# A change to a kernel

A Trainium2 kernel in raw Bass. Each change is traced through the code before it is run; then its result is given, and at the end why.

## The inputs

The reference program's inputs, by name, type and shape:

~~~text
x: float32 [64, 128, 256]
adj: int32 [64, 128, 128]
L0_gnn_ln1_g: float32 [256]
L0_gnn_ln1_b: float32 [256]
L0_gnn_ln2_g: float32 [256]
L0_gnn_ln2_b: float32 [256]
L0_gnn_wq: float32 [256, 256]
L0_gnn_bq: float32 [256]
L0_gnn_wk: float32 [256, 256]
L0_gnn_bk: float32 [256]
L0_gnn_wv: float32 [256, 256]
L0_gnn_bv: float32 [256]
L0_gnn_wo: float32 [256, 256]
L0_gnn_bo: float32 [256]
L0_gnn_w1: float32 [256, 1024]
L0_gnn_b1: float32 [1024]
L0_gnn_w2: float32 [1024, 256]
L0_gnn_b2: float32 [256]
L1_gnn_Wq: float32 [256, 256]
L1_gnn_Wk: float32 [256, 256]
L1_gnn_Wv: float32 [256, 256]
L1_gnn_Wo: float32 [256, 256]
L1_gnn_bo: float32 [256]
L1_gnn_gamma: float32 [256]
L1_gnn_beta: float32 [256]
~~~

## The kernel

This version passes the check below. Parts that the changes do not touch are left out, as marked.

~~~python
import concourse.bass as bass
from concourse import mybir
from contextlib import ExitStack
GRAPHS, NODES, D = 64, 128, 256
HEADS = 8
HD = D // HEADS
HIDDEN = 4 * D
PER = 4
GROUPS = GRAPHS // PER + 1
TOK = PER * NODES
KT = D // 128
HT = HIDDEN // 128
HPT = 128 // HD
# ... lines 14 to 20 left out
def size(g):
    return 2 if isinstance(g, int) and g in (0, GROUPS - 1) else PER
def pairs(g):
    return range(size(g) // 2)
def graph0(g):
    return 0 if isinstance(g, int) and g == 0 else PER * g - 2
def pair0(g):
    return 0 if isinstance(g, int) and g == 0 else 2 * g - 1
def ln0(g):
    return 0 if isinstance(g, int) and g == 0 else 13 * g - 6
def ln_end(g):
    return ln0(g) + 3 * size(g) + 1
def is_last(g):
    return isinstance(g, int) and g == GROUPS - 1
def toks(g):
    return slice(0, NODES * size(g))
def of_pair(q):
    return slice(2 * q, 2 * q + 2)
def build(nc, x, adj, ln1_g, ln1_b, ln2_g, ln2_b, wq, bq, wk, bk, wv, bv, wo, bo, w1, b1, w2, b2,
# ... lines 40 to 42 left out
    def group_of(t, inner, g):
        if isinstance(g, int) and g == 0:
            return t[0:2].rearrange(f"b {inner} -> n b {inner[-1]}")
        if isinstance(g, int) and g == GROUPS - 1:
            return t[GRAPHS - 2:GRAPHS].rearrange(f"b {inner} -> n b {inner[-1]}")
        return t[2:GRAPHS - 2].rearrange(f"(g b) {inner} -> g n b {inner[-1]}", b=PER)[g - 1]
    with ExitStack() as ctx:
        def sb(name, shape, dt=f32):
# ... lines 51 to 87 left out
        p_s = sb("p_s", [128, HPT, 4, NODES])
        neg_max = sb("neg_max", [128, HPT, 4])
        psum = sb("psum", [128, HPT, 4])
        rsum = sb("rsum", [128, HPT, 4])
        pT = sb("pT", [128, HPT, 4, NODES])
# ... lines 93 to 101 left out
        vo = sb("vo", [128, PER, D])
        p1 = sb("p1", [128, PER, NODES])
# ... lines 104 to 108 left out
        own = {"x2": xs[:, 0:2, :], "y": xs[:, 2:4, :], "x2T_f": qT, "x2T": nxT, "tT": kT, "vo": x_bo,
               "p1": adj_s, "p1T": bias0}
        usual = {"x2": x2, "y": y, "x2T_f": x2T_f, "x2T": x2T, "tT": tT, "vo": vo, "p1": p1, "p1T": p1T}
        def home(n, g):
            return (own if is_last(g) else usual)[n]
# ... lines 114 to 117 left out
        raw = {"wk": x1[:, 0:KT, :], "wq": x1[:, KT:2 * KT, :], "wv": square(pen1[:, :, :]),
               "wq1": x2[:, 0:KT, :], "wk1": x2[:, KT:2 * KT, :],
               "wv1": square(p1[:, :, :]), "wo1": square(p1T[:, :, :])}
        raw["wo"] = kT[:, :, 2 * NODES:]
        w1_raw = (flat(x2T_f[:, :, :]), flat(tT[:, :, :]))
        w2_raw = (y[:, :, :], vo[:, :, :])
        l1_T = {"wq1": x1_b2[:, 0:KT, :], "wk1": x1_b2[:, KT:2 * KT, :], "wv1": x2[:, 0:KT, :]}
        bv_cols = x1[:, KT, :].rearrange("p (t n) -> p t n", t=KT)
        lns = {n: dict(stats=sb(f"stats{n}", [128, PER, 6]), mv=sb(f"mv{n}", [128, PER, 2]),
                       ve=sb(f"ve{n}", [128, PER]), rstd=sb(f"rstd{n}", [128, PER])) for n in (1, 2, 3, 4)}
        def ln_of(n, g):
            return lns[4 if n == 3 and is_last(g) else n]
        bank = [ctx.enter_context(nc.psum_tensor(f"bank{i}", [128, 512], f32)) for i in range(8)]
        av_bank, wo_bank = 0, 1
        up_bank = (4, 5, 6, 7)
# ... lines 133 to 144 stand in the diff
        w_load = {n: sem(f"{n}_load") for n in ("wk", "wq", "wv", "wo", "w1", "w2", "l1")}
        vec_load, row_load, bo_load = sem("vec_load"), sem("row_load"), sem("bo_load")
        x0_load, x_load = sem("x0_load"), sem("x_load")
        adj_load = sem("adj_load")
# ... lines 149 to 165 left out
        act_k, act_q, act_v = sem("act_k"), sem("act_q"), sem("act_v")
        act_p, act_pT = sem("act_p"), sem("act_pT")
# ... lines 168 to 171 left out
        act_t, act_vo = sem("act_t"), sem("act_vo")
        act_p1, act_p1T = sem("act_p1"), sem("act_p1T")
        ln_dve = {n: sem(f"ln{n}_dve") for n in (1, 2, 3)}
# ... lines 175 to 181 left out
        dve_t, dve_vo = sem("dve_t"), sem("dve_vo")
        dve_s1, dve_r1 = sem("dve_s1"), sem("dve_r1")
        dve_y = sem("dve_y")
# ... lines 185 to 196 left out
        def _(sp):
            def load_x(g):
                if not (isinstance(g, int) and g <= 1):
                    sp.wait_ge(ln_dve[1], ln0(g))
# ... lines 201 to 235 left out
            with sp.Fori(4, GROUPS - 1) as g:
# ... lines 237 to 239 left out
            load_adj(GROUPS - 1)
            load_x(GROUPS - 1)
            for g in range(GROUPS - 4, GROUPS - 2):
                store(g)
            sp.wait_ge(dve_out, PER)
            sp.dma_start(group_of(out, "n d", GROUPS - 2), y[:, :, :]).then_inc(out_store, 16)
            for b in range(2):
                sp.wait_ge(dve_out, PER + b + 1)
                sp.dma_start(out[GRAPHS - 2 + b], home("y", GROUPS - 1)[:, b, :]).then_inc(out_store, 16)
            sp.wait_ge(out_store, 16 * (GROUPS + 1))
        @block.tensor
        def _(pe):
# ... lines 252 to 316 left out
            def norm_transpose(g):
                if isinstance(g, int) and g == 1:
                    pe.wait_ge(act_v, 1)
                    pe.wait_ge(dve_shift, 8)
                pe.wait_ge(ln_dve[1], ln_end(g))
# ... lines 322 to 325 left out
            def project_k(g, m):
                if isinstance(g, int) and g <= 2:
# ... lines 328 to 330 left out
                    elif g == 2:
                        pe.wait_ge(dve_lo, SPLIT["vo1"])
                if m == 1 and not (isinstance(g, int) and g <= 1):
                    pe.wait_ge(act_v, pair0(g) + 1)
# ... lines 335 to 338 left out
            def project_q(g, m, B=False):
                if m == 0:
                    pe.wait_ge(act_k, 2 * g + 1)
                elif B:
# ... lines 343 to 353 left out
                                   t == 0, t == KT - 1)
                last.then_inc(pe_v, 1)
            def scores(g, q):
                if q == 0:
# ... lines 358 to 363 stand in the diff
                    b, t = 2 * q + place // 2, place % 2
                    for r in range(HPT):
                        part = slice(HD * r, HD * r + HD)
                        last = mm(bank[r][:, nodes(place)], qT[part, t, nodes(b)], kT[part, t, nodes(b)],
                                  start=True, stop=True, tile_position=(HD * r, 0))
                last.then_inc(pe_s, 1)
            def p_transpose(g, q):
                for r in range(HPT):
                    pe.wait_ge(dve_p, 4 * (pair0(g) + q) + r + 1)
# ... lines 373 to 379 stand in the diff
                for place in range(4):
                    b, t = 2 * q + place // 2, place % 2
                    for r in range(HPT):
                        last = mm(bank[av_bank][HD * r:HD * r + HD, nodes(place)], v[:, b, HPT * t + r, :],
                                  pT[:, r, place, :], start=True, stop=True, tile_position=(0, HD * r))
                last.then_inc(pe_av, 1)
            def out_project(g, q):
                if isinstance(g, int) and g == 0:
                    pe.wait_ge(dve_wo, 1)
                pe.wait_ge(dve_attn, pair0(g) + q + 1)
                for b in range(2):
                    for t in range(KT):
                        last = mm3(bank[wo_bank][:, row(b)], both(avT, ALL, 2 * b + t), both(wo_p, ALL, t),
# ... lines 393 to 398 stand in the diff
                    pe.wait_ge(act_t, g)
                pe.wait_ge(ln_dve[2], ln_end(g))
                for t in range(KT):
                    for b in range(size(g)):
                        last = tr(bank[at("n2", g)[t]][:, nodes(b)], nx[:, b, 128 * t:128 * t + 128], ident[:, :])
                    last.then_inc(pe_n2T, 1)
            def mlp_up(g, j, A):
                if j == 0:
                    pe.wait_ge(dve_n2T, 2 * g + 2)
# ... lines 408 to 421 stand in the diff
                    last = mm3(bank[at("up", g)[j % 4]][:, toks(g)], both(w1_p, ALL, t, nodes(j)), both(n2T, ALL, t, toks(g)),
                               t == 0, t == KT - 1)
                last.then_inc(pe_up, 1)
            def mlp_down(g, q):
                if q == 0:
                    pe.wait_ge(dve_h, HT * g + 5)
                for b in (2 * q, 2 * q + 1):
                    for j in range(HT):
                        if b == 0:
                            pe.wait_ge(dve_h, HT * g + j + 1)
                        last = mm3(bank[at("down", g)[q]][:, row(b)], both(hT, ALL, j, nodes(b)), both(w2_p, ALL, j),
                                   j == 0, j == HT - 1)
                last.then_inc(pe_down, 1)
            def x2_transpose(g):
                pe.wait_ge(dve_x2, pair0(g) + size(g) // 2)
                for t in range(KT):
                    for b in range(size(g)):
                        last = tr(bank[at("x2", g)[t]][:, nodes(b)], home("x2", g)[:, b, 128 * t:128 * t + 128], ident[:, :])
                    last.then_inc(pe_x2T, 1)
            def t_project(g):
                pe.wait_ge(dve_x2T, 2 * g + 2)
                for m in range(KT):
                    for t in range(KT):
                        last = mm3(bank[at("t", g)[m]][:, toks(g)], both(qk1_p, ALL, t, nodes(m)),
                                   both(home("x2T", g), ALL, t, toks(g)),
                                   t == 0, t == KT - 1)
                    last.then_inc(pe_t, 1)
            def scores1(g, P):
# ... lines 450 to 453 left out
                for b in range(size(g)):
                    for t in range(KT):
                        last = mm(bank[at("s1", g)][:, nodes(b)], home("tT", g)[:, t, nodes(b)], home("x2T_f", g)[:, t, nodes(b)],
                                  start=(t == 0), stop=(t == KT - 1))
                last.then_inc(pe_s1, 1)
            def vo_project(g, q, A):
                if isinstance(g, int) and g == 0:
                    pe.wait_ge(dve_lo, SPLIT["vo1"])
                if A:
                    pe.wait_ge(dve_n2T, 2 * g + 3 + q)
                for b in (2 * q, 2 * q + 1):
                    for t in range(KT):
# ... lines 466 to 487 stand in the diff
                    pe.wait_ge(dve_lo, SPLIT["w1"])
                for j in range(4):
                    if first and j == 3:
                        pe.wait_ge(dve_lo, SPLIT["qk1"])
# ... lines 492 to 501 stand in the diff
                    mlp_up(gb, 6, A)
                if A:
                    out_project(ga, 0)
                if B:
                    mlp_up(gb, 7, A)
                if A2:
# ... lines 508 to 516 left out
                if A2:
# ... lines 518 to 520 left out
                if A2:
                    attend(ga, 1)
# ... lines 523 to 526 left out
                if A2:
# ... lines 528 to 535 left out
                if A:
                    n2_transpose(ga, P, B)
                if B:
                    scores1(gb, P)
                if P:
                    scores(gp, 0)
# ... lines 542 to 560 stand in the diff
                mlp_up(gb, 7, True)
                mlp_down(gb, 0)
                n2_transpose(ga, False, False)
                mlp_down(gb, 1)
                for j in range(4):
                    mlp_up(ga, j, False)
                x2_transpose(gb)
                for j in range(4, HT):
                    mlp_up(ga, j, False)
                t_project(gb)
                scores1(gb, False)
                vo_project(gb, 0, False)
                mlp_down(ga, 0)
                p1_transpose(gb)
                x2_transpose(ga)
                vo_project(gb, 1, False)
                t_project(ga)
                attend1(gb)
                scores1(ga, False)
                vo_project(ga, 0, False)
                p1_transpose(ga)
                attend1(ga)
# ... lines 583 to 605 left out
            attend(0, 0)
# ... lines 607 to 610 left out
            n2_transpose(0, False, False)
            project_q(1, 0)
            project_q(1, 1)
            scores(1, 0)
# ... lines 615 to 626 stand in the diff
            for n, src, k in vectors[:4]:
                act.dma_start(vec_rows[first_col[n]:first_col[n] + k, :], src.rearrange("(t p) -> t p", p=128)).then_inc(vec_load, 16)
            def identity(dst, src, **kw):
                return run(dst, src, ACT.Identity, **kw)
            def high(n, w, gain=None):
                act.wait_ge(w_load[n], 16)
                for t in range(KT):
                    last = run(w[0][:, t, :], raw[n][:, t, :], ACT.Copy, scale=gain[:, t:t + 1])
# ... lines 635 to 657 left out
            def k_copy(g, t):
                act.wait_ge(pe_k, 2 * g + t + 1)
                if t == 0:
                    act.wait_ge(pe_s, pair0(g))
# ... lines 662 to 665 left out
            def v_copy(g, q):
                act.wait_ge(pe_v, pair0(g) + q + 1)
                act.wait_ge(pe_av, pair0(g) - 1 if q == 0 and not (isinstance(g, int) and g < 2) else pair0(g))
                identity(v[:, of_pair(q), :, :],
                         bank[v_bank[q]][:, :].rearrange("p (b h d) -> p b h d", b=2, h=HEADS)).then_inc(act_v, 1)
            def exps(g, q, r):
                act.wait_ge(dve_s, 4 * (pair0(g) + q) + r + 1)
                for place in range(4):
                    last = run(bank[r][:, NODES * place:NODES * place + NODES], p_s[:, r, place, :], ACT.Exp, scale=-1.0,
                               bias=neg_max[:, r, place:place + 1], accum_out=psum[:, r, place:place + 1])
                last.then_inc(act_p, 1)
            def pT_copy(g, q, r):
                act.wait_ge(pe_pT, 4 * (pair0(g) + q) + r + 1)
                run(pT[:, r, :, :], bank[r][:, :].rearrange("p (h n) -> p h n", h=4), ACT.Identity).then_inc(act_pT, 1)
# ... lines 680 to 682 left out
            def attn_high(g, q):
                act.wait_ge(pe_av, pair0(g) + q + 1)
                act.wait_ge(pe_wo, pair0(g) + q)
                identity(avT[0][:, :, :], bank[av_bank][:, :].rearrange("p (h n) -> p h n", h=4)).then_inc(act_attn, 1)
            def n2T_copy(g):
                for t in range(KT):
                    act.wait_ge(pe_n2T, 2 * g + t + 1)
                    identity(n2T[0][:, t, toks(g)], bank[at("n2", g)[t]][:, toks(g)]).then_inc(act_n2T, 1)
            def gelu(g, j):
                act.wait_ge(pe_up, HT * g + j + 1)
                h = bank[at("up", g)[j % 4]][:, toks(g)]
                run(h, h, ACT.Gelu, bias=cols["b1"][:, j:j + 1]).then_inc(act_h, 1)
                act.wait_ge(act_h, HT * g + j + 1)
                act.wait_ge(pe_down, pair0(g))
                identity(hT[0][:, j, toks(g)], h).then_inc(act_h_hi, 1)
            def x2T_copy(g):
                for t in range(KT):
                    act.wait_ge(pe_x2T, 2 * g + t + 1)
                    identity(home("x2T_f", g)[:, t, toks(g)], bank[at("x2", g)[t]][:, toks(g)]).then_inc(act_x2T, 1)
            def x2T_high(g):
                for t in range(KT):
                    act.wait_ge(act_x2T, 2 * g + t + 1)
                    identity(home("x2T", g)[0][:, t, toks(g)], home("x2T_f", g)[:, t, toks(g)]).then_inc(act_x2T_hi, 1)
            def t_copy(g):
                act.wait_ge(pe_t, 2 * g + 1)
                run(home("tT", g)[:, 0, toks(g)], bank[at("t", g)[0]][:, toks(g)], ACT.Identity).then_inc(act_t, 1)
            def exps1(g):
                act.wait_ge(dve_s1, g + 1)
                act.wait_ge(dve_r1, g)
                for b in range(size(g)):
                    p = home("p1", g)[:, b, :]
                    run(p, p, ACT.Exp, scale=-1.0, bias=neg_max1[:, b:b + 1],
                        accum_out=sum1[:, b:b + 1]).then_inc(act_p1, 1)
            def vo_copy(g, q=0):
                act.wait_ge(pe_vo, pair0(g) + q + 1)
                run(home("vo", g)[:, of_pair(q), :], bank[at("vo", g)[q]][:, :].rearrange("p (b d) -> p b d", b=2), ACT.Identity).then_inc(act_vo, 1)
            def p1T_copy(g):
# ... lines 720 to 727 stand in the diff
                    gelu(gb, 0)
                    gelu(gb, 1)
# ... lines 730 to 735 stand in the diff
                if A:
                    attn_high(ga, 0)
                if B:
                    for j in range(5, HT):
                        gelu(gb, j)
                    run(probe[:, :], minus_half[:, 0:1], ACT.Exp)
                if isinstance(gb, int) and gb == 0:
                    layer1_high(1)
                if A2:
                    for r in range(HPT):
                        exps(ga, 1, r)
                if P:
                    nxT_copy(gp)
                if A2:
# ... lines 750 to 753 left out
                if A2:
# ... lines 755 to 761 left out
                if B:
                    t_copy(gb)
                if P:
                    q_copy(gp, 0)
# ... lines 766 to 790 stand in the diff
                for j in range(5, HT):
                    gelu(gb, j)
                n2T_copy(ga)
                for j in range(4):
                    gelu(ga, j)
                x2T_copy(gb)
                x2T_high(gb)
                for j in range(4, HT):
                    gelu(ga, j)
                t_copy(gb)
                run(probe[:, :], minus_half[:, 0:1], ACT.Exp)
                exps1(gb)
                p1T_copy(gb)
                x2T_copy(ga)
                x2T_high(ga)
                vo_copy(gb, 1)
                t_copy(ga)
                exps1(ga)
                vo_copy(ga)
                p1T_copy(ga)
# ... lines 811 to 824 left out
            exps(0, 0, 0)
            v_copy(0, 0)
            for r in range(1, HPT):
                exps(0, 0, r)
# ... lines 829 to 841 left out
            exps(1, 0, 0)
            exps(1, 0, 1)
            v_copy(1, 0)
            v_copy(1, 1)
# ... lines 846 to 857 stand in the diff
            V.memset(minus_half[:, :], -0.5).then_inc(dve_half, 1)
            def low(dst, src, hi, gain=None):
                if gain is None:
                    return V.tensor_tensor(dst, src, hi.bitcast(f32), ALU.subtract)
                return V.scalar_tensor_tensor(out=dst, in0=src, scalar=gain, in1=hi.bitcast(f32),
                                              op0=ALU.mult, op1=ALU.subtract)
            def shifts_kq():
                dve.wait_ge(pe_shift, 1)
                V.tensor_tensor(cols["bk"], bank[2][:, 0:KT], cols["bk"], ALU.add).then_inc(dve_shift, 1)
                V.tensor_tensor(cols["bq"], bank[2][:, KT:2 * KT], cols["bq"], ALU.add).then_inc(dve_shift, 1)
                dve.wait_ge(dve_shift, 3)
                V.tensor_scalar(cols["bq"], cols["bq"], SCALE0, None, ALU.mult).then_inc(dve_shift, 1)
            def shift_v():
                dve.wait_ge(pe_shift, 2)
                V.tensor_tensor(cols["bv"], bank[5][:, 0:KT], cols["bv"], ALU.add).then_inc(dve_shift, 1)
                dve.wait_ge(dve_shift, 5)
                dve.wait_ge(dve_lo, SPLIT["wq"])
                V.tensor_copy(bv_cols, cols["bv"][:, :, None].to_broadcast([128, KT, 128])).then_inc(dve_shift, 1)
            def shift_bo():
                dve.wait_ge(pe_shift, 3)
                dve.wait_ge(bo_load, 16)
                V.tensor_tensor(rows["bo"][:, :], bank[4][:, 0:D], rows["bo"][:, :], ALU.add).then_inc(dve_shift, 1)
            def shifts_up():
                dve.wait_ge(pe_shift, 4)
                V.tensor_tensor(cols["b1"], bank[7][:, 0:HT], cols["b1"], ALU.add).then_inc(dve_shift, 1)
            def low_weight(n, w, gain):
                dve.wait_ge(act_hi, SPLIT[n])
                for t in range(KT):
                    last = low(w[1][:, t, :], raw[n][:, t, :], w[0][:, t, :], gain[:, t:t + 1])
# ... lines 887 to 897 left out
            def l1_copy(i, n):
                dve.wait_ge(pe_l1, 1 + i)
                V.tensor_copy(l1_T[n], bank[l1_bank[i]][:, :].rearrange("p (c d) -> p c d", c=KT)).then_inc(dve_l1, 1)
# ... lines 901 to 904 left out
            def sums(n, g, src, graphs):
                for b in graphs:
                    V.bn_stats(ln_of(n, g)["stats"][:, b, :], src[:, b, :]).then_inc(ln_dve[n], 1)
            def moments(n, g):
                t, s, k = ln_of(n, g), ln_dve[n], size(g)
                dve.wait_ge(s, ln0(g) + k)
                dve.sem_inc(stand_dve, 1)
                for b in range(k):
                    V.bn_aggr(t["mv"][:, b, :], t["stats"][:, b, :]).then_inc(s, 1)
                dve.wait_ge(s, ln0(g) + 2 * k)
                dve.wait_ge(ln_pool[n], g)
                V.tensor_scalar(t["ve"][:, 0:k], t["mv"][:, 0:k, 1], EPS, None, ALU.add).then_inc(s, 1)
            def normed(n, g, src, dst):
                t, s = ln_of(n, g), ln_dve[n]
                dve.wait_ge(ln_pool[n], g + 1)
                dve.sem_inc(stand_dve, 1)
                for b in range(size(g)):
                    V.tensor_scalar(dst[:, b, :], src[:, b, :], t["mv"][:, b, 0:1], t["rstd"][:, b:b + 1],
                                    ALU.subtract, ALU.mult).then_inc(s, 1)
            def x_of(g):
                return x_bo if isinstance(g, int) and g == 0 else xs
            def sums1(g):
                if isinstance(g, int) and g == 0:
# ... lines 928 to 931 left out
            def norm1(g):
                if not (isinstance(g, int) and g < 2):
# ... lines 934 to 939 left out
            def biased(g, q, r):
                dve.wait_ge(pe_s, pair0(g) + q + 1)
                if q == 0 and r == 0:
                    dve.wait_ge(pool_bias, g + 1)
                dve.sem_inc(stand_dve, 1)
                for place in range(4):
                    last = V.tensor_tensor_reduce(
                        p_s[:, r, place, :], bank[r][:, NODES * place:NODES * place + NODES],
                        bias0[:, 2 * q + place // 2, :], -1.0, -3.0 * MASKED, ALU.add, ALU.min, neg_max[:, r, place:place + 1])
                last.then_inc(dve_s, 1)
            def divided(g, q, r):
                count = 4 * (pair0(g) + q) + r + 1
                dve.wait_ge(act_p, count)
                V.reciprocal(rsum[:, r, :], psum[:, r, :]).then_inc(dve_r, 1)
                dve.wait_ge(dve_r, count)
                V.tensor_tensor(p_s[:, r, :, :], bank[r][:, :].rearrange("p (h n) -> p h n", h=4),
                                rsum[:, r, :, None].to_broadcast([128, 4, NODES]), ALU.mult).then_inc(dve_p, 1)
            def pT_copy(g, q, r):
                dve.wait_ge(pe_pT, 4 * (pair0(g) + q) + r + 1)
                V.tensor_copy(pT[:, r, :, :], bank[r][:, :].rearrange("p (h n) -> p h n", h=4)).then_inc(dve_pT, 1)
# ... lines 960 to 962 left out
            def attn_low(g, q):
                dve.wait_ge(act_attn, pair0(g) + q + 1)
                low(avT[1][:, :, :], bank[av_bank][:, :].rearrange("p (h n) -> p h n", h=4),
                    avT[0][:, :, :]).then_inc(dve_attn, 1)
            def residual1(g, q, B):
                dve.wait_ge(pe_wo, pair0(g) + q + 1)
# ... lines 969 to 972 left out
                V.tensor_tensor(x1[:, of_pair(q), :], bank[wo_bank][:, :].rearrange("p (b d) -> p b d", b=2),
                                x_bo[:, of_pair(q), :], ALU.add).then_inc(dve_x1, 1)
            def sums2(g, q):
                dve.wait_ge(dve_x1, pair0(g) + q + 1)
# ... lines 977 to 980 left out
            def n2T_low(g):
                for t in range(KT):
                    dve.wait_ge(act_n2T, 2 * g + t + 1)
                    low(n2T[1][:, t, toks(g)], bank[at("n2", g)[t]][:, toks(g)], n2T[0][:, t, toks(g)]).then_inc(dve_n2T, 1)
            def h_low(g, j):
                dve.wait_ge(act_h_hi, HT * g + j + 1)
                low(hT[1][:, j, toks(g)], bank[at("up", g)[j % 4]][:, toks(g)], hT[0][:, j, toks(g)]).then_inc(dve_h, 1)
            def residual2(g, q):
                dve.wait_ge(pe_down, pair0(g) + q + 1)
                if q == 0:
                    dve.wait_ge(pool_x1b, g + 1)
                    if not is_last(g):
                        dve.wait_ge(dve_y, graph0(g))
                V.tensor_tensor(home("x2", g)[:, of_pair(q), :], bank[at("down", g)[q]][:, :].rearrange("p (b d) -> p b d", b=2),
                                x1_b2[:, of_pair(q), :], ALU.add).then_inc(dve_x2, 1)
            def x2T_low(g):
                for t in range(KT):
                    dve.wait_ge(act_x2T_hi, 2 * g + t + 1)
                    x_p = home("x2T", g)
                    low(x_p[1][:, t, toks(g)], bank[at("x2", g)[t]][:, toks(g)], x_p[0][:, t, toks(g)]).then_inc(dve_x2T, 1)
            def t_copy(g):
                dve.wait_ge(pe_t, 2 * g + 2)
                V.tensor_copy(home("tT", g)[:, 1, toks(g)], bank[at("t", g)[1]][:, toks(g)]).then_inc(dve_t, 1)
            def biased1(g):
# ... lines 1005 to 1007 left out
                for b in range(size(g)):
                    last = V.tensor_tensor_reduce(home("p1", g)[:, b, :], bank[at("s1", g)][:, NODES * b:NODES * b + NODES],
                                                  pen1[:, b, :], -1.0, -3.0 * MASKED, ALU.add, ALU.min, neg_max1[:, b:b + 1])
# ... lines 1011 to 1017 stand in the diff
            def residual3(g, q):
                if q == 0:
                    dve.wait_ge(dve_r1, g + 1)
                    dve.wait_ge(pool_x2b, g + 1)
                    if not is_last(g):
                        dve.wait_ge(out_store, 16 * g)
                dve.wait_ge(pe_av1, pair0(g) + q + 1)
                for b in (2 * q, 2 * q + 1):
                    V.scalar_tensor_tensor(out=home("y", g)[:, b, :], in0=bank[at("av1", g)[q]][:, D * (b % 2):D * (b % 2) + D],
                                           scalar=rsum1[:, b:b + 1], in1=home("x2", g)[:, b, :],
                                           op0=ALU.mult, op1=ALU.add).then_inc(dve_y, 1)
            def sums3(g):
                dve.wait_ge(dve_y, graph0(g) + size(g))
                dve.sem_inc(stand_dve, 1)
                sums(3, g, home("y", g), range(size(g)))
            def norm3(g):
                normed(3, g, home("y", g), home("y", g))
            def gained3(g):
                o, t = home("y", g), ln_of(3, g)
                dve.wait_ge(ln_dve[3], ln0(g) + 2 * size(g))
                dve.wait_ge(row_load, ROWS_ALL)
                for b in range(size(g)):
                    V.scalar_tensor_tensor(out=o[:, b, :], in0=o[:, b, :], scalar=t["mv"][:, b, 0:1], in1=rows["gamma"][:, :],
                                           op0=ALU.subtract, op1=ALU.mult).then_inc(ln_dve[3], 1)
            def shifted3(g):
                o, t = home("y", g), ln_of(3, g)
                dve.wait_ge(ln_pool[3], g + 1)
                dve.wait_ge(ln_dve[3], ln_end(g))
                for b in range(size(g)):
                    V.scalar_tensor_tensor(out=o[:, b, :], in0=o[:, b, :], scalar=t["rstd"][:, b:b + 1], in1=rows["beta"][:, :],
                                           op0=ALU.mult, op1=ALU.add).then_inc(dve_out, 1)
# ... lines 1049 to 1066 stand in the diff
                if A:
# ... lines 1068 to 1077 stand in the diff
                    for j in range(4, HT):
                        h_low(gb, j)
                if A2:
                    biased(ga, 1, 0)
                if P:
                    norm1(gp)
                if A:
                    sums2(ga, 0)
                    if not A2:
                        moments(2, ga)
                if A2:
                    biased(ga, 1, 1)
                    biased(ga, 1, 2)
                    biased(ga, 1, 3)
                    if isinstance(gb, int) and gb == 0:
                        l1_low(1, "vo1", vo1_p, 1.0)
                    divided(ga, 1, 0)
                if B:
                    residual2(gb, 0)
                if A2:
                    divided(ga, 1, 1)
                    divided(ga, 1, 2)
                    divided(ga, 1, 3)
                if P:
                    nxT_low(gp)
                if B and size(gb) > 2:
                    residual2(gb, 1)
# ... lines 1105 to 1122 stand in the diff
                    biased1(gb)
                if P:
# ... lines 1125 to 1156 stand in the diff
                moments(2, ga)
                h_low(gb, 5)
                h_low(gb, 6)
                h_low(gb, 7)
# ... lines 1161 to 1167 stand in the diff
                for j in range(4, HT):
                    h_low(ga, j)
                t_copy(gb)
                biased1(gb)
                vo_copy(gb, 0)
                inverse_sums1(gb)
# ... lines 1174 to 1176 left out
                for q in pairs(gb):
                    residual3(gb, q)
                biased1(ga)
                sums3(gb)
                inverse_sums1(ga)
                moments(3, gb)
                gained3(gb)
                residual3(ga, 0)
                sums3(ga)
                moments(3, ga)
# ... lines 1187 to 1190 left out
            moments(1, 0)
            dve.wait_ge(pe_cols, 1)
            V.tensor_copy(vec_cols[:, :], bank[4][:, 0:COLS]).then_inc(dve_cols, 1)
            dve.wait_ge(dve_cols, 1)
            V.tensor_scalar(ln1_gs[:, :], cols["ln1_g"], SCALE0, None, ALU.mult).then_inc(dve_shift, 1)
# ... lines 1196 to 1202 left out
            moments(1, 1)
            biased(0, 0, 0)
            shift_v()
            for r in range(1, HPT):
                biased(0, 0, r)
# ... lines 1208 to 1210 left out
            divided(0, 0, 0)
            shifts_up()
            divided(0, 0, 1)
            divided(0, 0, 2)
            divided(0, 0, 3)
# ... lines 1216 to 1223 left out
            moments(2, 0)
# ... lines 1225 to 1227 left out
            for r in range(HPT):
                biased(1, 0, r)
            divided(1, 0, 0)
            low_w2(0)
            divided(1, 0, 1)
            divided(1, 0, 2)
            low_w2(1)
            divided(1, 0, 3)
            l1_low(0, "qk1", qk1_p, SCALE1)
            turn(2, 1, 0, None)
            turn(3, 2, 1, 0)
            with dve.Fori(3, GROUPS - 2) as g:
                turn(g + 1, g, g - 1, g - 2)
            turn(GROUPS - 1, GROUPS - 2, GROUPS - 3, GROUPS - 4)
            last_turn(GROUPS - 1, GROUPS - 2, GROUPS - 3)
        @block.gpsimd
        def _(pool):
# ... lines 1245 to 1251 left out
            def rstd(n, g):
                k = size(g)
                pool.wait_ge(ln_dve[n], ln0(g) + 2 * k + 1)
                t = ln_of(n, g)
                P.tensor_tensor(t["rstd"][:, 0:k], t["ve"][:, 0:k], minus_half[:, 0:k], ALU.pow).then_inc(ln_pool[n], 1)
# ... lines 1257 to 1273 left out
            def bias(g):
                k = size(g)
                pool.wait_ge(dve_s, 4 * pair0(g))
# ... lines 1277 to 1279 left out
            def mask1(g):
                k = size(g)
                pool.wait_ge(dve_s1, g)
# ... lines 1283 to 1291 left out
            def first_x_plus_bo():
                pool.wait_ge(ln_dve[1], ln_end(0))
                pool.wait_ge(dve_shift, 7)
                P.tensor_tensor(x_bo[:, 0:2, :], x_bo[:, 0:2, :], row_of("bo", 2), ALU.add).then_inc(pool_xbo, 1)
            def x_plus_bo(g):
                k = size(g)
                pool.wait_ge(x_load, 16 * g)
                pool.wait_ge(dve_x1, pair0(g))
                P.tensor_tensor(x_bo[:, 0:k, :], xs[:, 0:k, :], row_of("bo", k), ALU.add).then_inc(pool_xbo, 1)
            def x1_plus_b2(g):
                k = size(g)
                pool.wait_ge(dve_x1, pair0(g) + k // 2)
                if isinstance(g, int) and g == 0:
                    pool.wait_ge(row_load, ROWS_ALL)
                    pool.wait_ge(pe_l1_mm, 1)
                else:
                    pool.wait_ge(dve_x2, pair0(g))
                P.tensor_tensor(x1_b2[:, 0:k, :], x1[:, 0:k, :], row_of("b2", k), ALU.add).then_inc(pool_x1b, 1)
            def x2_plus_bo(g):
                k = size(g)
                pool.wait_ge(pe_x2T, 2 * g + 2)
                x = home("x2", g)
                P.tensor_tensor(x[:, 0:k, :], x[:, 0:k, :], row_of("bo1", k), ALU.add).then_inc(pool_x2b, 1)
            def gain(g, graphs):
                pool.wait_ge(ln_dve[3], ln_end(g) - size(g) + graphs)
                o = home("y", g)
                P.tensor_tensor(o[:, 0:graphs, :], o[:, 0:graphs, :], row_of("gamma", graphs), ALU.mult).then_inc(pool_out, 1)
            def offset(g, graphs):
                pool.wait_ge(pool_out, 2 * g + 1)
                o = home("y", g)
# ... lines 1322 to 1339 stand in the diff
                    rstd(2, ga)
# ... lines 1341 to 1358 stand in the diff
                x2_plus_bo(ga)
                rstd(3, gb)
                rstd(3, ga)
            rstd(1, 0)
# ... lines 1363 to 1366 left out
            rstd(1, 1)
            pool.wait_ge(ln_dve[1], ln_end(1))
# ... lines 1369 to 1372 left out
            rstd(2, 0)
            pool.wait_ge(ln_dve[2], ln_end(0))
# ... lines 1375 to 1378 left out
            turn(2, 1, 0, None)
            turn(3, 2, 1, 0)
            with pool.Fori(3, GROUPS - 2) as g:
                turn(g + 1, g, g - 1, g - 2)
            turn(GROUPS - 1, GROUPS - 2, GROUPS - 3, GROUPS - 4)
            last_turn(GROUPS - 1, GROUPS - 2, GROUPS - 3)
# ... lines 1385 to 1403 left out
~~~

## The check

Each version is built for the chip and then run in the instruction-level simulator with its race detector on. The run must end, and the outputs must be finite and agree with the reference within bounds. A version can fail by a data race, a semaphore race, a deadlock, NaN or inf, wrong values, a read of memory that it has not written, or a refusal by the build. The simulator fills memory that was never written with NaN and refuses most reads of bytes that still belong to an earlier tile.

## Change 1, to the kernel above

~~~diff
--- before.py
+++ after.py
@@ -133,12 +133,16 @@
         down_bank = (4, 5)
         nx_bank, k_bank, q_bank, v_bank = (6, 7), (5, 6), (5, 4), (6, 5)
         x2_bank, t_bank, s1_bank, vo_bank = (7, 4), (7, 4), 5, (6, 7)
-        p1_bank, av1_bank, n2_bank = 4, (6, 7), (6, 7)
+        p1_bank, av1_bank, n2_bank = 0, (2, 3), (6, 7)
         usual_banks = dict(up=up_bank, down=down_bank, n2=n2_bank, x2=x2_bank, t=t_bank, s1=s1_bank, vo=vo_bank,
                            p1=p1_bank, av1=av1_bank)
         own_banks = dict(up=(0, 1, 2, 3), down=(0,), n2=(2, 3), x2=(2, 3), t=(2, 3), s1=1, vo=(0,), p1=3, av1=(2,))
         l1_bank, l1_mm_bank = (5, 4, 5), (7, 5)
         def at(n, g):
+            if n == "p1" and isinstance(g, int) and g == GROUPS - 2:
+                return 4
+            if n == "av1" and isinstance(g, int) and g == GROUPS - 2:
+                return (6, 7)
             if n == "n2" and isinstance(g, int) and g == 0:
                 return own_banks["n2"]
             return (own_banks if is_last(g) else usual_banks)[n]
@@ -358,6 +362,8 @@
                     pe.wait_ge(act_k, 2 * g + 2)
                     pe.wait_ge(act_q, 2 * g + 2)
                 pe.wait_ge(dve_x1, pair0(g) + q)
+                if q == 1 and not (isinstance(g, int) and g == 1):
+                    pe.wait_ge(dve_y, graph0(g - 1))
                 if isinstance(g, int) and g == 1:
                     pe.wait_ge(dve_n2T, 2)
                 for place in range(4):
@@ -373,7 +379,9 @@
                     for place in range(4):
                         last = tr(bank[r][:, nodes(place)], p_s[:, r, place, :], ident[:, :])
                     last.then_inc(pe_pT, 1)
-            def attend(g, q):
+            def attend(g, q, gc=None):
+                if gc is not None:
+                    pe.wait_ge(act_p1T, gc + 1)
                 pe.wait_ge(act_pT, 2 * (pair0(g) + q) + 2)
                 pe.wait_ge(dve_pT, 2 * (pair0(g) + q) + 2)
                 pe.wait_ge(act_v, pair0(g) + q + 1)
@@ -393,6 +401,8 @@
                                    t == 0, t == KT - 1)
                 last.then_inc(pe_wo, 1)
             def n2_transpose(g, P, B):
+                if is_last(g):
+                    pe.wait_ge(dve_y, graph0(g - 1))
                 if P:
                     pe.wait_ge(act_k, 2 * g + 4)
                 if B:
@@ -408,14 +418,12 @@
                 if is_last(g):
                     if j >= 4:
                         pe.wait_ge(dve_h, HT * g + j - 3)
-                elif j == 0:
-                    pe.wait_ge(act_p1T, g)
                 elif j == 1 and A:
                     pe.wait_ge(act_v, pair0(g + 1) + size(g + 1) // 2)
                 elif j == 2:
-                    pe.wait_ge(dve_y, graph0(g) - 2 if not isinstance(g, int) or g > 1 else graph0(g))
+                    pe.wait_ge(dve_vo, pair0(g) - 1 if not isinstance(g, int) or g > 1 else pair0(g))
                 elif j == 3:
-                    pe.wait_ge(dve_y, graph0(g))
+                    pe.wait_ge(dve_vo, pair0(g))
                 elif j >= 4:
                     pe.wait_ge(dve_h, HT * g + j - 3)
                 for t in range(KT):
@@ -466,22 +474,28 @@
                         last = mm3(bank[at("vo", g)[q]][:, row(b)], both(home("x2T", g), ALL, t, nodes(b)), both(vo1_p, ALL, t),
                                    t == 0, t == KT - 1)
                 last.then_inc(pe_vo, 1)
-            def p1_transpose(g):
+            def p1_transpose(g, ga=None):
+                if ga is not None:
+                    pe.wait_ge(act_pT, 2 * pair0(ga) + 1)
                 pe.wait_ge(act_p1, graph0(g) + size(g))
                 for b in range(size(g)):
                     last = tr(bank[at("p1", g)][:, nodes(b)], home("p1", g)[:, b, :], ident[:, :])
                 last.then_inc(pe_p1T, 1)
             def attend1(g):
                 pe.wait_ge(act_p1T, g + 1)
-                pe.wait_ge(act_vo, g + 1)
-                if size(g) > 2:
-                    pe.wait_ge(dve_vo, g)
+                if is_last(g):
+                    pe.wait_ge(act_vo, 2)
+                elif isinstance(g, int) and g == GROUPS - 2:
+                    pe.wait_ge(act_vo, 1)
+                    pe.wait_ge(dve_vo, pair0(g) + 1)
+                else:
+                    pe.wait_ge(dve_vo, pair0(g + 1))
                 for q in pairs(g):
                     for b in (2 * q, 2 * q + 1):
                         last = mm(bank[at("av1", g)[q]][:, row(b)], home("p1T", g)[:, b, :], home("vo", g)[:, b, :], start=True, stop=True)
                     last.then_inc(pe_av1, 1)
-            def turn(gp, ga, gb):
-                P, A, B = gp is not None, ga is not None, gb is not None
+            def turn(gp, ga, gb, gc):
+                P, A, B, C = gp is not None, ga is not None, gb is not None, gc is not None
                 A2 = A and size(ga) > 2
                 first = isinstance(gb, int) and gb == 0
                 if first:
@@ -492,10 +506,14 @@
                     mlp_up(gb, j, A)
                 if A:
                     p_transpose(ga, 0)
+                if C:
+                    p1_transpose(gc, ga)
                 if B:
                     mlp_up(gb, 4, A)
                 if A:
-                    attend(ga, 0)
+                    attend(ga, 0, gc)
+                if C:
+                    attend1(gc)
                 if B:
                     mlp_up(gb, 5, A)
                 if B:
@@ -542,19 +560,18 @@
                 if B:
                     for q in pairs(gb):
                         vo_project(gb, q, A)
-                    p1_transpose(gb)
                 if P and size(gp) > 2:
                     if B:
                         pe.wait_ge(dve_s1, gb + 1)
                     project_v(gp, 1)
-                if B:
-                    attend1(gb)
-            def last_turn(ga, gb):
+            def last_turn(ga, gb, gc):
                 for j in range(4):
                     mlp_up(gb, j, True)
                 p_transpose(ga, 0)
+                p1_transpose(gc, ga)
                 mlp_up(gb, 4, True)
-                attend(ga, 0)
+                attend(ga, 0, gc)
+                attend1(gc)
                 mlp_up(gb, 5, True)
                 mlp_up(gb, 6, True)
                 out_project(ga, 0)
@@ -615,12 +632,12 @@
             project_v(1, 0)
             project_v(1, 1)
             l1_product(0)
-            turn(2, 1, 0)
-            turn(3, 2, 1)
+            turn(2, 1, 0, None)
+            turn(3, 2, 1, 0)
             with pe.Fori(3, GROUPS - 2) as g:
-                turn(g + 1, g, g - 1)
-            turn(GROUPS - 1, GROUPS - 2, GROUPS - 3)
-            last_turn(GROUPS - 1, GROUPS - 2)
+                turn(g + 1, g, g - 1, g - 2)
+            turn(GROUPS - 1, GROUPS - 2, GROUPS - 3, GROUPS - 4)
+            last_turn(GROUPS - 1, GROUPS - 2, GROUPS - 3)
         @block.scalar
         def _(act):
             run = nc.scalar.activation
@@ -720,8 +737,8 @@
                 act.wait_ge(pe_p1T, g + 1)
                 run(home("p1T", g)[:, 0:size(g), :], bank[at("p1", g)][:, toks(g)].rearrange("p (b n) -> p b n", b=size(g)),
                     ACT.Identity).then_inc(act_p1T, 1)
-            def turn(gp, ga, gb):
-                P, A, B = gp is not None, ga is not None, gb is not None
+            def turn(gp, ga, gb, gc):
+                P, A, B, C = gp is not None, ga is not None, gb is not None, gc is not None
                 A2 = A and size(ga) > 2
                 if B:
                     run(probe[:, :], minus_half[:, 0:1], ACT.Gelu)
@@ -730,6 +747,8 @@
                 if A:
                     pT_copy(ga, 0, 0)
                     pT_copy(ga, 0, 2)
+                if C:
+                    p1T_copy(gc)
                 if B:
                     for j in range(2, 5):
                         gelu(gb, j)
@@ -766,25 +785,22 @@
                     q_copy(gp, 1)
                 if A:
                     n2T_copy(ga)
-                if B:
-                    exps1(gb)
                 if P:
                     exps(gp, 0, 0)
-                if B:
-                    vo_copy(gb)
-                    p1T_copy(gb)
-                if P:
                     exps(gp, 0, 1)
+                    exps(gp, 0, 2)
                     if size(gp) > 2:
                         v_copy(gp, 1)
-                    exps(gp, 0, 2)
                     exps(gp, 0, 3)
-            def last_turn(ga, gb):
+                if B:
+                    exps1(gb)
+            def last_turn(ga, gb, gc):
                 run(probe[:, :], minus_half[:, 0:1], ACT.Gelu)
                 gelu(gb, 0)
                 gelu(gb, 1)
                 pT_copy(ga, 0, 0)
                 pT_copy(ga, 0, 2)
+                p1T_copy(gc)
                 for j in range(2, 5):
                     gelu(gb, j)
                 attn_high(ga, 0)
@@ -846,12 +862,12 @@
             exps(1, 0, 2)
             exps(1, 0, 3)
             layer1_high(0)
-            turn(2, 1, 0)
-            turn(3, 2, 1)
+            turn(2, 1, 0, None)
+            turn(3, 2, 1, 0)
             with act.Fori(3, GROUPS - 2) as g:
-                turn(g + 1, g, g - 1)
-            turn(GROUPS - 1, GROUPS - 2, GROUPS - 3)
-            last_turn(GROUPS - 1, GROUPS - 2)
+                turn(g + 1, g, g - 1, g - 2)
+            turn(GROUPS - 1, GROUPS - 2, GROUPS - 3, GROUPS - 4)
+            last_turn(GROUPS - 1, GROUPS - 2, GROUPS - 3)
         @block.vector
         def _(dve):
             V = nc.vector
@@ -1011,7 +1027,7 @@
                 last.then_inc(dve_s1, 1)
             def vo_copy(g, q=1):
                 dve.wait_ge(pe_vo, pair0(g) + q + 1)
-                V.tensor_copy(vo[:, of_pair(q), :], bank[at("vo", g)[q]][:, :].rearrange("p (b d) -> p b d", b=2)).then_inc(dve_vo, 1)
+                V.tensor_copy(home("vo", g)[:, of_pair(q), :], bank[at("vo", g)[q]][:, :].rearrange("p (b d) -> p b d", b=2)).then_inc(dve_vo, 1)
             def inverse_sums1(g):
                 dve.wait_ge(act_p1, graph0(g) + size(g))
                 V.reciprocal(rsum1[:, 0:size(g)], sum1[:, 0:size(g)]).then_inc(dve_r1, 1)
@@ -1049,18 +1065,13 @@
             def turn(gp, ga, gb, gc):
                 P, A, B, C = gp is not None, ga is not None, gb is not None, gc is not None
                 A2 = A and size(ga) > 2
-                if C:
-                    sums3(gc)
                 if B:
                     h_low(gb, 0)
                 if A:
                     pT_copy(ga, 0, 1)
                     pT_copy(ga, 0, 3)
-                if C:
-                    moments(3, gc)
                 if B:
                     h_low(gb, 1)
-                if B:
                     h_low(gb, 2)
                 if P:
                     sums1(gp)
@@ -1068,10 +1079,12 @@
                     attn_low(ga, 0)
                 if B:
                     h_low(gb, 3)
+                if C:
+                    inverse_sums1(gc)
+                    for q in pairs(gc):
+                        residual3(gc, q)
                 if P:
                     moments(1, gp)
-                if C:
-                    norm3(gc)
                 if A:
                     residual1(ga, 0, B)
                 if B:
@@ -1105,18 +1118,23 @@
                 if A2:
                     pT_copy(ga, 1, 1)
                     pT_copy(ga, 1, 3)
+                if C:
+                    sums3(gc)
+                    moments(3, gc)
+                if A2:
                     attn_low(ga, 1)
                 if B:
                     x2T_low(gb)
                 if A2:
                     residual1(ga, 1, B)
-                if A2:
                     sums2(ga, 1)
                     moments(2, ga)
                 if A and B:
                     norm2(ga)
                 if B:
                     t_copy(gb)
+                if C:
+                    norm3(gc)
                 if A:
                     n2T_low(ga)
                 if B:
@@ -1125,32 +1143,25 @@
                     biased(gp, 0, 0)
                     biased(gp, 0, 1)
                     biased(gp, 0, 2)
-                if B and size(gb) > 2:
-                    vo_copy(gb)
-                if P:
-                    biased(gp, 0, 3)
-                if B:
-                    inverse_sums1(gb)
-                if P:
-                    divided(gp, 0, 0)
                 if B:
                     for q in pairs(gb):
-                        residual3(gb, q)
-                if P:
-                    divided(gp, 0, 1)
-                    divided(gp, 0, 2)
-                    divided(gp, 0, 3)
+                        vo_copy(gb, q)
+                if P:
+                    for r in range(3, HPT):
+                        biased(gp, 0, r)
+                    for r in range(HPT):
+                        divided(gp, 0, r)
             def last_turn(ga, gb, gc):
-                sums3(gc)
                 h_low(gb, 0)
                 pT_copy(ga, 0, 1)
                 pT_copy(ga, 0, 3)
-                moments(3, gc)
                 h_low(gb, 1)
                 h_low(gb, 2)
                 attn_low(ga, 0)
                 h_low(gb, 3)
-                norm3(gc)
+                inverse_sums1(gc)
+                for q in pairs(gc):
+                    residual3(gc, q)
                 residual1(ga, 0, True)
                 h_low(gb, 4)
                 sums2(ga, 0)
@@ -1161,7 +1172,10 @@
                 norm2(ga)
                 residual2(gb, 0)
                 n2T_low(ga)
+                sums3(gc)
+                moments(3, gc)
                 residual2(gb, 1)
+                norm3(gc)
                 for j in range(4):
                     h_low(ga, j)
                 x2T_low(gb)
@@ -1322,18 +1336,14 @@
                 P.tensor_tensor(o[:, 0:graphs, :], o[:, 0:graphs, :], row_of("beta", graphs), ALU.add).then_inc(pool_out, 1)
             def turn(gp, ga, gb, gc):
                 P, A, B, C = gp is not None, ga is not None, gb is not None, gc is not None
-                if C:
-                    rstd(3, gc)
                 if P:
                     rstd(1, gp)
                     pool.wait_ge(ln_dve[1], ln_end(gp))
-                if C:
-                    gain(gc, size(gc))
-                    offset(gc, size(gc))
-                if P:
                     adjacency(gp)
                     edges(gp)
                     bias(gp)
+                if C:
+                    rstd(3, gc)
                 if B:
                     x2_plus_bo(gb)
                 if A and B:
@@ -1341,18 +1351,21 @@
                     pool.wait_ge(ln_dve[2], ln_end(ga))
                 if P:
                     x_plus_bo(gp)
+                if C:
+                    gain(gc, size(gc))
+                    offset(gc, size(gc))
                 if A:
                     x1_plus_b2(ga)
                     mask1(ga)
                 if P:
                     move_up(gp)
             def last_turn(ga, gb, gc):
+                rstd(2, ga)
+                pool.wait_ge(ln_dve[2], ln_end(ga))
                 rstd(3, gc)
                 pool.wait_ge(ln_dve[3], ln_end(gc))
                 gain(gc, size(gc))
                 offset(gc, size(gc))
-                rstd(2, ga)
-                pool.wait_ge(ln_dve[2], ln_end(ga))
                 x1_plus_b2(ga)
                 x2_plus_bo(gb)
                 mask1(ga)
~~~

### Trace

Step 1. Inventory, in diff order.
- Banks: `p1_bank` 4 becomes 0, `av1_bank` (6, 7) becomes (2, 3); group GROUPS-2 = 15 keeps 4 and (6, 7).
- `scores`: q == 1 waits on `dve_y`. `attend` optionally waits on `act_p1T`. `n2_transpose` of the last group waits on `dve_y`.
- `mlp_up`: j == 0 loses `act_p1T`; j == 2, 3 move from `dve_y` to `dve_vo`.
- `p1_transpose` gains an `act_pT` wait; `attend1` has new `act_vo`/`dve_vo` counts.
- PE turns: `p1_transpose` and `attend1` go from the end of the turn (gb) to the middle of the next (gc).
- ACT: `p1T_copy(gc)` is early, `exps1(gb)` is last, `vo_copy(gb)` is dropped.
- DVE: `vo_copy` does both pairs; `inverse_sums1`, `residual3`, `sums3`, `moments`, `norm3` are delayed.
- Pool: `rstd(3, gc)`, `gain`, `offset` are later.

Step 2. Bank 0. Does `p1_transpose(gc, ga)` overwrite unread pT data? In turn(4, 3, 2, 1), pair0(3) = 5, so it waits act_pT >= 11. ACT adds 2 per pair, and its first copy of this pair is r = 0, giving 11. `attend(3, 0, 1)` then waits act_p1T >= 2, the copy out of bank 0, before writing `av_bank` 0. Both handovers are closed.

Step 3. Banks 2 and 3. `attend` waits act_pT and dve_pT for all four r, so `attend1(gc)` may write. DVE reads them in `residual3`. `scores(3, 1)` waits dve_y >= graph0(2) = 6, which is groups 0 and 1 (2 + 4). For g = 2 it is graph0(1) = 2, and g = 1 has no gc. Group 16 has no q = 1; its `n2_transpose` waits dve_y >= graph0(15) = 58, groups 0 to 14. These hold.

Step 4. `vo` counts. DVE copies both pairs, so after group g the total is pair0(g + 1): 1 after group 0, 3 after group 1, 29 after group 14. `attend1` asks for exactly that. In `last_turn`, `vo_copy(15, 0)` makes 30 = pair0(15) + 1 and ACT's `vo_copy(gb, 1)` makes act_vo 1; `vo_copy(ga)` makes 2. Counts agree. The next write of `vo` waits on `pe_vo`, issued after `attend1(gc)` on PE, whose matmuls complete in order according to the Trainium skill's TensorE page.

Step 5. Sums and y. Does `exps1(gb)` overwrite `sum1` before `inverse_sums1(gc)` reads it? It waits dve_r1 >= g, which that reciprocal supplies, earlier in DVE's turn. `residual2` waits dve_y >= graph0(g) before replacing x2; `residual3` waits `out_store` before replacing y. No overwrite found.

Step 6. Could the delay form a cycle? DVE reaches `residual3(gc)` after `h_low(gb, 3)` and `attn_low(ga, 0)`. PE has issued `attend1(gc)` before `mlp_up(gb, 5)`, and what it needs comes from ACT's `p1T_copy(gc)` ahead of gelu 2 and DVE's two pT copies. Pool's `rstd(3, gc)` precedes `rstd(2, ga)`, and DVE issues `moments(3, gc)` before `norm2(ga)`. In `last_turn` Pool takes `rstd(2, ga)` first and DVE runs `norm2(ga)` first. No cycle on the printed lines.

Step 7. Waits that left with the removed blocks. The old turn ended in `p1_transpose(gb)`, waiting `act_p1`, and hence `dve_s1`, since `exps1` waits on it. That also told PE that `biased1(gb)` had finished reading `s1_bank` = 5. What tells PE now, before `mlp_up` j = 1 writes bank 5?

Step 8. Middle trip, gp = 5, gb = 3: size(5) = 4, so PE executes `pe.wait_ge(dve_s1, gb + 1)` before `project_v(gp, 1)`. Bank 5 is released by that, and v's reader by j == 1's `act_v` wait. Ordered.

Step 9. Final trip, turn(16, 15, 14, 13). size(16) = 2, so `if P and size(gp) > 2` is false and that `dve_s1` wait is skipped. PE after `scores1(14)` in bank 5:
- `scores(16, 0)`: waits act_k 34, act_q 34, dve_x1 31. None follows `biased1(14)`.
- `vo_project(14, q)`: waits dve_n2T 31 and 32.
- `last_turn`: `mlp_up(15, 0)` waits dve_n2T >= 32, then writes bank 4. `mlp_up(15, 1)` waits act_v >= pair0(16) + 1 = 32 and writes bank 5.

Step 10. Does any of these imply `biased1(14)` is done? DVE issues `n2T_low(15)` before `biased1(14)`, so dve_n2T = 32 says nothing of it. For act_v, value 32 is `v_copy(16, 0)`. It is in left-out lines, but in ACT's turn everything from `q_copy(gp, 1)` on is printed, and only `v_copy(gp, 1)` under `size(gp) > 2` appears there; so the q = 0 copy comes earlier, ahead of `exps(gp, 0, 0)` and of `exps1(gb)`. It depends on `pe_v` and `pe_av`, not on scores of layer 1. The first wait covering it is j == 2's dve_vo >= 29, since `vo_copy(14, ...)` follows `biased1(14)` on DVE; it comes after the j = 1 matmuls.

Step 11. Could `mlp_up(15, 0)` have another wait? The j == 0 branch lost `act_p1T >= g`, which gave this order in the old code (together with `p1_transpose`). `last_turn` on PE begins directly with the `mlp_up` loop. So PE's write of bank 5 and DVE's `biased1(14)` read of bank 5 are unordered. The Trainium skill's PSUM page says that two engines on one bank and quadrant at once raise a collision, with no arbitration by the chip.

Step 12. Remaining bank 4, j = 0: its last users are t and q; `scores(16, 0)` waits act_q 34, the copy of q from bank 4. Banks 6 and 7 are held by dve_vo 28 or 29. Only bank 5 is open.

Step 13. Weighing. Counts, bank 0, banks 2/3 and the queue orders close. The open place is bank 5 at the seam between the last ordinary turn and `last_turn`: the short final group skips the only `dve_s1` wait left. The missing order exists on every run, whether or not timing makes the accesses meet, so a race detector should report it before any wrong value is compared. The forecast is a data race.

Verdict before the run: it fails with a data race (chance of passing: 10 in 100).

### Result

The version failed with a data race.

~~~text
PsumBankConflict: PSUM bank conflict (core 0): PE WRITE(bank5) and the earlier DVE READ(bank5) both use PSUM bank 5, partitions 0-31, and nothing orders them: the earlier instruction is DVE instruction #2445 and engine PE is only synchronized with DVE instructions through #2438.
Prior Instruction I-4683 : DVE TENSOR_TENSOR_REDUCE_ADD_MIN out=[dt.float32@p1_set+384:[[512, 128], [1, 128]], dt.float32@neg_max1_set+3:[[4, 128], [1, 1]]] in=[dt.float32@bank5_set+384:[[512, 128], [1, 128]], dt.float32@pen1_set+384:[[512, 128], [1, 128]], 3000000000000000300000000000000, -1] isa_opcode=174 verify=True op_name=TENSOR_TENSOR_REDUCE_ADD_MIN rd1_en=True subdim=0 shape=CustomDveShape.TTSS imm2=0.0 row=1 perf_max=0 stateful=False 
Current Instruction I-2256 :  PE Matmult wait:S[act_v]>=32 out=[dt.float32@bank5_set:[[512, 128], [1, 512]]] in=[dt.float32r@n2T_hi_set:[[1024, 128], [1, 512]], dt.float32r@w1_hi_set+128:[[2048, 128], [1, 128]]] start_tensor_calc=True stop_tensor_calc=False tile_size=(128, 128) tile_position=(0, 0) 
~~~

## Trying a fix

Step 9 of the trace found this fault. I-2256 is `mlp_up(15, 1)`, whose `act_v` wait for 32 does not cover I-4683, `biased1(14)` reading bank 5. DVE #2445 lies beyond the #2438 that PE has observed; size(16) = 2 skips `dve_s1`.

~~~diff
--- before.py
+++ after.py
@@ -561,7 +561,7 @@
                     for q in pairs(gb):
                         vo_project(gb, q, A)
+                if B:
+                    pe.wait_ge(dve_s1, gb + 1)
                 if P and size(gp) > 2:
-                    if B:
-                        pe.wait_ge(dve_s1, gb + 1)
                     project_v(gp, 1)
             def last_turn(ga, gb, gc):
~~~

In turn(16, 15, 14, 13) PE now waits for `dve_s1` 15, the last reduction of `biased1(14)`, before `last_turn` writes bank 5. The scores it needs are already issued, so no cycle appears, and the next increment needs `scores1(15)`, issued later. Other turns keep the same wait at the same place. The main risk is a second fault in `last_turn` that this one hid; its printed counts for banks, `vo` and `y` close. Chance of passing: 85 in 100.

The patched version passed the check.

The run confirms the wait and the absence of a second fault that the check sees; it was not run on a chip. The patch cures the fault. PE now waits for `biased1(14)` before `mlp_up(15, 0)`, which writes bank 4, although only `mlp_up(15, 1)` needs bank 5, so that possible overlap is given up.

## Why change 1 failed

The check's rule is that two engines' uses of one PSUM bank in the same quadrant of partitions need an order. In the passing kernel `p1_transpose(gb)`, whose `act_p1` follows `dve_s1` through `exps1`, and j == 0's `act_p1T` >= g both gave it. The change moved one and dropped the other. By the Trainium skill's PSUM page, simultaneous use of one bank and quadrant raises a collision without arbitration; an early write would also destroy unread scores.

The trace in hindsight. The forecast was right, and steps 9 and 10 decided it. Two details are false.

Step 7: "The old turn ended in `p1_transpose(gb)`". The old turn's last call was `attend1(gb)`; `p1_transpose(gb)` stood earlier in that turn.

Step 10: "j == 2's dve_vo >= 29". The code gives pair0(15) - 1 = 28; 29 belongs to j == 3. The conclusion survives, since 28 is reached by `vo_copy(14, 0)`, after `biased1(14)`.

Step 10 inferred the place of `v_copy(16, 0)`, which stands in left-out lines, from the printed tail of ACT's turn; the message settles that the `act_v` wait does not cover the read. The pass of the patched version supports steps 2 to 6 in the simulator.

To carry over. When work moves into the next turn, list every read or write of a shared PSUM bank by another engine whose completion the moved or deleted waits implied. Then run the seam to the final turn with the short group's size, since a remaining wait may sit under a size condition that is false there.
